# A change to a kernel

A Trainium2 kernel in raw Bass. Each change is traced through the code before it is run; then its result is given, and at the end why.

## The inputs

The reference program's inputs, by name, type and shape:

~~~text
x: float32 [6250, 128]
src: int32 [206250]
dst: int32 [206250]
edge_attr_16: float32 [206250, 16]
edge_attr_16_n2: float32 [206250, 16]
L0_gnn_weight: float32 [128, 128]
L0_gnn_bias: float32 [128]
L1_gnn_Wq: float32 [128, 64]
L1_gnn_Wang_k: float32 [128, 16]
L1_gnn_Wlin_k: float32 [128, 64]
L1_gnn_W1k: float32 [16, 64]
L1_gnn_b1k: float32 [64]
L1_gnn_W2k: float32 [64, 64]
L1_gnn_Wang_v: float32 [128, 16]
L1_gnn_Wlin_v: float32 [128, 128]
L1_gnn_W1v: float32 [16, 64]
L1_gnn_b1v: float32 [64]
L1_gnn_W2v: float32 [64, 128]
L1_gnn_Wdot: float32 [8, 8]
L1_gnn_Wout: float32 [128, 128]
~~~

## The kernel

This version passes the check below. Parts that the changes do not touch are left out, as marked.

~~~python
from contextlib import ExitStack
import math
import numpy as np
import concourse.bass as bass
from concourse import mybir
F32 = mybir.dt.float32
BF16 = mybir.dt.bfloat16
F16 = mybir.dt.float16
I32 = mybir.dt.int32
F8 = mybir.dt.float8e4
FR = mybir.dt.float32r
U8 = mybir.dt.uint8
# ... lines 13 to 152 left out
def find_crowded(nc, a, crowded, spent, coarse, node, node_half, rows_by, dst_short, NB, G):
    TILES = a["dst"].shape[1] // P
    with ExitStack() as ctx:
# ... lines 156 to 179 left out
        block = ctx.enter_context(nc.Block())
# ... lines 181 to 227 left out
def build_by_lists(nc, sem, a, T, flag, value, same_row, ident, dinv, first_edge, last_edge, has_edges, coarse, node,
# ... lines 229 to 245 left out
    with ExitStack() as ctx:
# ... lines 247 to 317 left out
        block = ctx.enter_context(nc.Block())
# ... lines 319 to 603 left out
def build_adjacency(nc, sem, a, src_s, T_flat, dt, parts, flag, value, q_first, same_row, ident, dinv, first_edge, last_edge,
# ... lines 605 to 614 left out
    with ExitStack() as ctx:
# ... lines 616 to 659 left out
        before = sb("before", [P, NB])
# ... lines 661 to 703 left out
        block = ctx.enter_context(nc.Block())
# ... lines 705 to 977 left out
def propagate(nc, l0, sem, a, T, flag, value, parts, q_first, ident, dinv, x_res, feats, by_block, NB, G):
# ... lines 979 to 999 left out
    with ExitStack() as ctx:
# ... lines 1001 to 1037 left out
        block = ctx.enter_context(nc.Block())
# ... lines 1039 to 1298 left out
def propagate_full(nc, l0, sem, a, T, flag, value, in_order, ident, dinv, x_res, feats, by_block, NB, halves):
# ... lines 1300 to 1308 left out
    with ExitStack() as ctx:
# ... lines 1310 to 1336 left out
        block = ctx.enter_context(nc.Block())
# ... lines 1338 to 1445 left out
                        nc.vector.tensor_tensor(S1[q % 2][:, 0:n, :],
                                                turned[q % 2][:, 0:n * P].rearrange("p (b d) -> p b d", d=D),
                                                U[:, b:b + n, :], ALU.add).then_inc(looped, 1)
                        dve.wait_ge(looped, k * NQ + q + 1)
                        last = nc.vector.tensor_tensor(U[:, b:b + n, :], S1[q % 2][:, 0:n, :],
                                                       dinv2[:, b:b + n].unsqueeze(2).to_broadcast([P, n, D]), ALU.mult)
                        if q == NQ - 1:
                            last.then_inc(u_ready, 1)
                in_hops(dve, hop)
                dve.wait_ge(s1_added, HOPS * NQ)
                dve.wait_ge(u_ready, HOPS + 1)
                nc.vector.reciprocal(dinv2[:], dinv[:]).then_inc(final, 1)
                dve.wait_ge(final, 1)
                nc.vector.scalar_tensor_tensor(out=U[:], in0=x_res[:], scalar=ALPHA * HOPS / (1.0 - ALPHA),
                                               in1=dinv2[:].unsqueeze(2).to_broadcast([P, NB, D]),
                                               op0=ALU.mult, op1=ALU.mult).then_inc(final, 1)
                dve.wait_ge(final, 2)
                nc.vector.tensor_tensor(feats[:], feats[:], U[:], ALU.add).then_inc(final, 1)
                dve.wait_ge(final, 3)
                dve.wait_ge(kept, 48)
                dve.wait_ge(w_in, 16 * (2 + H))
                nc.vector.tensor_tensor(x_res[:], x_res[:], l0["bias_row"][:].unsqueeze(1).to_broadcast([P, NB, D]),
                                        ALU.add).then_inc(biased, 1)
                dve.wait_ge(biased, 1)
            where(nc, dve, flag, value, body)
def first_layer(nc, l0, att, a, whole_sem, spent, NB, ident, x_res, feats, dinv, x1_table, q_out, q_place, q_table, G):
    Q = [(b, min(4, NB - b)) for b in range(0, NB, 4)]
    NQ = len(Q)
    with ExitStack() as ctx:
        def sb(name, shape, dt=F32):
            return ctx.enter_context(nc.sbuf_tensor(f"l0_{name}", shape, dt))
        def pair(name, shape):
            return [sb(f"{name}{s}", shape) for s in range(2)]
        def ps(name):
            return ctx.enter_context(nc.psum_tensor(f"l0_{name}", [P, 512], F32))
        def sem(name):
            held = ctx.enter_context(nc.semaphore(f"l0_{name}"))
            spent.append(held.num)
            return held
        wdot, mid_dst = l0["wdot"], l0["mid_dst"]
        w = sb("w", [D, D])
        wq_t = sb("wq_t", [DQ, D])
        eps = sb("eps", [P, 1])
        share = sb("share", [P, NB])
        f_t = pair("f_t", [D, 4, P])
        z = pair("z", [P, 4, D])
        stats = pair("stats", [P, 4, 6])
        mv = pair("mv", [P, 4, 2])
        sd = pair("sd", [P, 4])
        rs = pair("rs", [P, 4])
        x_t = pair("x_t", [D, 4, P])
        wqd = sb("wqd", [D, DQ])
        q_all = sb("q_all", [P, NB, DQ])
        middle = G // 2 * GE
        mid_low = sb("mid_low", [P, 1], I32)
        mid_high = sb("mid_high", [P, 1], I32)
        mid_ix = sb("mid_ix", [P, 1], I32)
        mid_q = sb("mid_q", [P, DQ])
        w_all_f = sb("w_all_f", [4 * EA, 4 * D])
        w_hi = sb("w_hi", [4 * EA, 4 * D], FR)
        w_lo = sb("w_lo", [4 * EA, 4 * D], FR)
        ones = sb("ones", [P, 2 * H])
        by_head = sb("by_head", [P, 2 * H])
        iota_i = sb("iota_i", [P, P], I32)
        stack, gate_w, wlin_k, wlin_v, b1 = att["stack"], att["gate_w"], att["wlin_k"], att["wlin_v"], att["b1"]
        w2k, w2v, head_sum, iota = att["w2k"], att["w2v"], att["head_sum"], att["iota"]
        f_ps = [ps("f_ps0"), ps("f_ps1")]
        y_ps = [ps("y_ps0"), ps("y_ps1")]
        x_ps = [ps("x_ps0"), ps("x_ps1")]
        q_ps = [ps("q_ps0"), ps("q_ps1")]
        w_in, const, q_ready = sem("w_in"), sem("const"), sem("q_ready")
        e_w_in, w_clear, w_cut, stacked = sem("e_w_in"), sem("w_clear"), sem("w_cut"), sem("stacked")
        gates_clear, keys_clear, heads, head_set = sem("gates_clear"), sem("keys_clear"), sem("heads"), sem("head_set")
        n_w = 16 * 13
        mid_set, mid_stored = sem("mid_set"), sem("mid_stored")
        mid_got = whole_sem("mid_got")
        shared = sem("shared")
        f_turned, f_copied, multiplied, summed = sem("f_turned"), sem("f_copied"), sem("multiplied"), sem("summed")
        measured, aggregated, rooted, inverted = sem("measured"), sem("aggregated"), sem("rooted"), sem("inverted")
        normalised, stored = sem("normalised"), sem("stored")
# ... lines 1526 to 1532 stand in the diff
        def cols(t, q):
            return t[:, 0:Q[q][1] * P].rearrange("p (j c) -> p j c", c=P)
        @block.sync
        def _(sp):
            sp.dma_start(w[:], a["w0_t"]).then_inc(w_in, 16)
            sp.dma_start(wq_t[:], a["wq_t"]).then_inc(w_in, 16)
            sp.wait_ge(w_clear, 1)
            for n, name in enumerate(("wang_k_t", "wang_v_t")):
                sp.dma_start(w_all_f[:, n * D:(n + 1) * D],
                             a[name].unsqueeze(0).to_broadcast([4, EA, D])).then_inc(e_w_in, 16)
            for n in range(2):
                for g in range(2):
                    at = 2 * D + n * D + g * HID
                    sp.dma_start(w_all_f[g * 2 * EA:(g + 1) * 2 * EA, at:at + HID],
                                 a["W1"][:, n * HID:(n + 1) * HID].unsqueeze(0).to_broadcast([2, EA, HID])
                                 ).then_inc(e_w_in, 16)
            for dst, name in ((wlin_k, "Wlin_k"), (wlin_v, "Wlin_v")):
                sp.dma_start(dst[:], a[name]).then_inc(e_w_in, 16)
            sp.wait_ge(keys_clear, 1)
            for g in range(2):
                sp.dma_start(w2k[g * HID:(g + 1) * HID, g * DQ:(g + 1) * DQ], a["W2k"]).then_inc(e_w_in, 16)
            sp.dma_start(w2v[:], a["W2v"].unsqueeze(0).to_broadcast([2, HID, D])).then_inc(e_w_in, 16)
            for n in range(2):
                sp.dma_start(b1[n][:], a["b1"][n * HID:(n + 1) * HID, :].unsqueeze(0).to_broadcast([2, HID, 1])
                             ).then_inc(e_w_in, 16)
            for q, (b, n) in enumerate(Q):
                if q == 4:
                    sp.wait_ge(w_cut, 2)
                    for part, cut in enumerate((w_hi, w_lo)):
                        sp.dma_start(stack[part:P:2, :].bitcast(F32), cut[:, 2 * D:4 * D].bitcast(F32)).then_inc(stacked, 16)
                    sp.wait_ge(gates_clear, 1)
                    for part, cut in enumerate((w_hi, w_lo)):
                        for g in range(2):
                            rows = slice(g * 2 * EA, (g + 1) * 2 * EA)
                            sp.dma_start(gate_w[g * 64 + part:(g + 1) * 64:2, g:4:2, :].bitcast(F32),
                                         cut[rows, 0:2 * D].rearrange("r (n d) -> r n d", d=D).bitcast(F32)).then_inc(stacked, 16)
                sp.wait_ge(normalised, q + 1)
                sp.dma_start(x1_table[b * P:(b + n) * P, :].rearrange("(j p) d -> p j d", p=P),
                             quad(x_res, q)).then_inc(stored, 16)
            sp.wait_ge(q_kept, NQ)
            sp.dma_start(q_table.rearrange("(b p) q -> p b q", p=P), q_all[:]).then_inc(q_tabled, 16)
            sp.wait_ge(mid_got, 16)
            sp.wait_ge(q_scattered, 16 * NB)
            sp.dma_start(q_out[1:2, :], mid_q[0:1, :]).then_inc(mid_stored, 16)
            sp.wait_ge(stored, 16 * NQ)
            sp.wait_ge(stacked, 96)
            sp.wait_ge(mid_stored, 16)
        @block.gpsimd
        def _(pool):
            nc.gpsimd.memset(eps[:], EPS).then_inc(const, 1)
            nc.gpsimd.memset(w_all_f[:], 0.0).then_inc(w_clear, 1)
            nc.gpsimd.memset(w2k[:], 0.0).then_inc(keys_clear, 1)
            nc.gpsimd.memset(gate_w[:].bitcast(F32), 0.0).then_inc(gates_clear, 1)
            nc.gpsimd.iota(iota_i[:], [[1, P]], base=0, channel_multiplier=0).then_inc(head_set, 1)
            nc.gpsimd.memset(ones[:], 1.0).then_inc(heads, 1)
            nc.gpsimd.memset(head_sum[:], 0.0).then_inc(heads, 1)
            pool.wait_ge(heads, 2)
            nc.gpsimd.affine_select(out=by_head[:], in_=ones[:], compare_op=ALU.is_ge, fill=0.0, base=0,
                                    pattern=[[-(DQ // H), 2 * H]], channel_multiplier=1).then_inc(heads, 1)
            pool.wait_ge(heads, 3)
            for p in range(4):
                nc.gpsimd.affine_select(out=head_sum[:, p, p * 2 * H:(p + 1) * 2 * H], in_=by_head[:],
                                        compare_op=ALU.is_ge, fill=0.0, base=DQ // H - 1,
                                        pattern=[[DQ // H, 2 * H]], channel_multiplier=-1).then_inc(head_set, 1)
            for q, (b0, n) in enumerate(Q):
                pool.wait_ge(q_kept, q + 1)
                for b in range(b0, b0 + n):
                    if b == NB - 2:
                        pool.wait_ge(mid_set, 3)
                        pool.wait_ge(q_tabled, 16)
                        nc.gpsimd.indirect_dma_start(
                            mid_q[:], None, q_table,
                            bass.IndirectOffsetOnAxis(ap=mid_ix[:, 0:1], axis=0)).then_inc(mid_got, 16)
                    nc.gpsimd.indirect_dma_start(
                        q_out, bass.IndirectOffsetOnAxis(ap=q_place[:, b:b + 1], axis=0),
                        q_all[:, b, :], None).then_inc(q_scattered, 16)
        @block.tensor
        def _(pe):
            def turn(q):
                if q >= 2:
                    pe.wait_ge(f_copied, q - 1)
                for j in range(Q[q][1]):
                    tr = nc.tensor.transpose(f_ps[q % 2][:, j * P:(j + 1) * P], feats[:, Q[q][0] + j, :], ident[:])
                tr.then_inc(f_turned, 1)
            def multiply(q):
                pe.wait_ge(f_copied, q + 1)
                if q >= 2:
                    pe.wait_ge(summed, q - 1)
                for j in range(Q[q][1]):
                    mm = nc.tensor.matmul(y_ps[q % 2][:, j * D:(j + 1) * D], f_t[q % 2][:, j, :], w[:], start=True, stop=True)
                mm.then_inc(multiplied, 1)
            def turn_x(q):
                pe.wait_ge(normalised, q + 1)
                if q >= 2:
                    pe.wait_ge(x_copied, q - 1)
                for j in range(Q[q][1]):
                    tr = nc.tensor.transpose(x_ps[q % 2][:, j * P:(j + 1) * P], x_res[:, Q[q][0] + j, :], ident[:])
                tr.then_inc(x_turned, 1)
            def queries(q):
                pe.wait_ge(x_copied, q + 1)
                if q == 0:
                    pe.wait_ge(q_ready, 1)
                if q >= 2:
                    pe.wait_ge(q_kept, q - 1)
                for j in range(Q[q][1]):
                    mm = nc.tensor.matmul(q_ps[q % 2][:, j * DQ:(j + 1) * DQ], x_t[q % 2][:, j, :], wqd[:],
                                          start=True, stop=True)
                mm.then_inc(q_done, 1)
            for q in range(2):
                turn(q)
            pe.wait_ge(w_in, 32)
            nc.tensor.matmul(q_ps[1][:, 0:DQ], wq_t[:], wdot[:], start=True, stop=True).then_inc(q_done, 1)
            for q in range(NQ + 2):
                if q < NQ:
                    multiply(q)
                if q + 2 < NQ:
                    turn(q + 2)
                if q >= 2:
                    turn_x(q - 2)
                    queries(q - 2)
        @block.scalar
        def _(act):
            def copy_f(q):
                act.wait_ge(f_turned, q + 1)
                if q >= 2:
                    act.wait_ge(multiplied, q - 1)
                nc.scalar.copy(f_t[q % 2][:, 0:Q[q][1], :], cols(f_ps[q % 2], q)).then_inc(f_copied, 1)
            def root(q):
                n = Q[q][1]
                act.wait_ge(aggregated, q + 1)
                nc.scalar.activation(sd[q % 2][:, 0:n], mv[q % 2][:, 0:n, 1], ACT.Sqrt, bias=eps[:, 0:1]).then_inc(rooted, 1)
            def copy_x(q):
                act.wait_ge(x_turned, q + 1)
                if q >= 2:
                    act.wait_ge(q_done, q)
                nc.scalar.copy(x_t[q % 2][:, 0:Q[q][1], :], cols(x_ps[q % 2], q)).then_inc(x_copied, 1)
            def keep_q(q):
                n = Q[q][1]
                act.wait_ge(q_done, q + 2)
                nc.scalar.copy(quad(q_all, q), q_ps[q % 2][:, 0:n * DQ].rearrange("p (j c) -> p j c", c=DQ)).then_inc(q_kept, 1)
            act.wait_ge(const, 1)
            for q in range(2):
                copy_f(q)
            act.wait_ge(q_done, 1)
            nc.scalar.copy(wqd[:], q_ps[1][:, 0:DQ]).then_inc(q_ready, 1)
            for q in range(NQ + 2):
                if q + 2 < NQ:
# ... lines 1680 to 1690 left out
        def _(dve):
# ... lines 1692 to 1722 left out
            for q in range(NQ + 1):
# ... lines 1724 to 1727 left out
                if q == 2:
                    dve.wait_ge(w_cut, 1)
                    nc.vector.tensor_tensor(w_lo[:], w_all_f[:], w_hi[:].bitcast(F32), ALU.subtract).then_inc(w_cut, 1)
                    dve.wait_ge(head_set, 1)
# ... lines 1732 to 1740 left out
def locate_edges(nc, a, spent, ident, dinv, first_edge, last_edge, has_edges, by_place, dinv_s, src_s, fpos, q_place, row_first,
# ... lines 1742 to 1745 left out
    with ExitStack() as ctx:
# ... lines 1747 to 1773 left out
        ordered = [sb(f"ordered{n}", [NB, P]) for n in range(2)]
# ... lines 1775 to 1794 left out
        block = ctx.enter_context(nc.Block())
# ... lines 1796 to 1936 left out
    late = (quads // 2 - 1, quads // 2, quads - 1)
    return [q for q in range(quads) if q not in late] + list(late)
def part_of(q):
    return min(quad_order(49).index(q) // 2, PART_COUNT - 1)
def row_block(row_parts, b):
    return (row_parts[0], b) if b < row_parts[0].shape[1] else (row_parts[1], b - row_parts[0].shape[1])
def edge_attention(nc, att, feats, a, whole_sem, spent, parts, x1_table, src_ix, q_first, same_row, neg_table, keep_table, sums_table, ident,
                   fpos, end_x, end_ix, row_first, need, row_parts, G):
    N = G // 2
    BATCH = 4
    before = list(spent)
    spent.clear()
    NBATCH = -(-N // BATCH)
    LAG = 7
    VR = 8
    XR = 3
    K = 2 * GT
    with ExitStack() as ctx:
        def sb(name, shape, dt=F32):
            return ctx.enter_context(nc.sbuf_tensor(f"e_{name}", shape, dt))
        def pair(name, shape, dt=F32):
            return [sb(f"{name}{s}", shape, dt) for s in range(2)]
        def sem(name):
            held = ctx.enter_context(nc.semaphore(f"e_{name}"))
            spent.append(held.num)
            return held
        def sems(name):
            return [sem(f"{name}0"), sem(f"{name}1")]
        stack, gate_w, wlin_k, wlin_v, b1 = att["stack"], att["gate_w"], att["wlin_k"], att["wlin_v"], att["b1"]
        w2k, w2v, head_sum, iota = att["w2k"], att["w2v"], att["head_sum"], att["iota"]
        free = 0
        def of_feats(blocks):
            nonlocal free
            free += blocks
            return feats[:, free - blocks:free, :]
        x_rows = [of_feats(K) for s in range(XR)]
        q_rows = pair("q_rows", [P, GT, 2, DQ])
        sh = pair("sh", [P, GE], FR)
        ea = pair("ea", [P, GE], FR)
        same = pair("same", [P, GE])
        x_t = pair("x_t", [P, 2, GE])
        q_t = [of_feats(GT).rearrange("p k d -> p (k d)") for s in range(2)]
        x_gk = [of_feats(K).rearrange("p (g t) d -> p g (t d)", g=2) for s in range(2)]
        x_gv = sb("x_gv", [P, VR, 2, GE])
        hid_k = pair("hid_k", [P, GE])
        hid_v = sb("hid_v", [P, VR, GE])
        rkq = sb("rkq", [P, GE])
        prod = pair("prod", [P, GE])
        neg = pair("neg", [P, 2 * P + 1])
        keep = pair("keep", [P, 2 * P + 1])
        top = sb("top", [P, 2 * P])
        most = sb("most", [P, 2 * P])
        drop = sb("drop", [P, 2 * P])
        weight = sb("weight", [P, 2 * P])
        lsum = sb("lsum", [P, 2 * P])
        w_t = pair("w_t", [P, BATCH * K * H])
        ml_t = pair("ml_t", [P, BATCH * K * 2 * H])
        lw = sb("lw", [P, K * H, D // H])
        weighted = pair("weighted", [P, K, D])
        spot = pair("spot", [P, K, P])
        out_rows = pair("out_rows", [P, K, ROW])
        turn_ps = ctx.enter_context(nc.psum_tensor("e_turn_ps", [P, 2, GE], F32))
        ring_ps = [ctx.enter_context(nc.psum_tensor(f"e_ring_ps{s}", [P, 2, GE], F32)) for s in range(2)]
        q_ps = ctx.enter_context(nc.psum_tensor("e_q_ps", [P, GE], F32))
        score_ps = ctx.enter_context(nc.psum_tensor("e_score_ps", [P, 2 * P + K], F32))
        const, cleared = sem("const"), sem("cleared")
        by_pair = fpos[:, 0:G * GT].rearrange("p (g i t) -> p i g t", g=2, t=GT)
        x_got = [whole_sem(f"x_got{s}") for s in range(XR)]
        sh_in = sems("sh_in")
        ea_in = sems("ea_in")
        q_in = sems("q_in")
        same_in = sems("same_in")
        p_xt, p_gk, p_gv, p_hid, p_q = sem("p_xt"), sem("p_gk"), sem("p_gv"), sem("p_hid"), sem("p_q")
        p_lk, p_rk, p_score = sem("p_lk"), sem("p_rk"), sem("p_score")
        p_lv, p_rv, p_seg, p_wt = sem("p_lv"), sem("p_rv"), sem("p_seg"), sem("p_wt")
        a_xt, a_hid, a_exp, a_wt, a_out, a_rows = (sem("a_xt"), sem("a_hid"), sem("a_exp"), sem("a_wt"), sem("a_out"),
                                                   sem("a_rows"))
        v_gk, v_gv, v_q, v_rkq, v_prod = sem("v_gk"), sem("v_gv"), sem("v_q"), sem("v_rkq"), sem("v_prod")
        v_spot, v_lw, v_weighted = sem("v_spot"), sem("v_lw"), sem("v_weighted")
        v_top, v_most, v_drop, v_lsum = sem("v_top"), sem("v_most"), sem("v_drop"), sem("v_lsum")
# ... lines 2017 to 2023 stand in the diff
            return 0 <= i < N
        def chain_at(i):
            n, p = divmod(i - BATCH, BATCH)
            return n if p == 0 and 0 <= n < NBATCH else None
        def scored_by(n):
            return min((n + 1) * BATCH, N)
        def place(i, n):
            return 5 * i + n if i < N else 5 * N + 2 * (i - N) + n
        ITERATIONS = range(-1, N + LAG + 1)
        @block.sync
        def _(sp):
            clear_spent(sp, before)
            def load(i):
                s = i % 2
                cols = [slice(group(i, g) * GE, (group(i, g) + 1) * GE) for g in range(2)]
                if i >= 2:
                    sp.wait_ge(p_gv, i - 1)
                for g in range(2):
                    sp.dma_start(sh[s][g * 64:(g + 1) * 64, :].bitcast(F32),
                                 parts["sh"][:, cols[g]].unsqueeze(1).to_broadcast([2 * EA, 2, GE])).then_inc(sh_in[s], 16)
                if i >= 2:
                    sp.wait_ge(p_hid, 2 * (i - 1))
                for g in range(2):
                    sp.dma_start(ea[s][g * 64:(g + 1) * 64, :].bitcast(F32),
                                 parts["ea"][:, cols[g]].unsqueeze(1).to_broadcast([2 * EA, 2, GE])).then_inc(ea_in[s], 16)
                if i >= 2:
                    sp.wait_ge(p_q, i - 1)
                sp.dma_start(q_rows[s][:].rearrange("p t g q -> p (t g q)"),
                             q_first[i * 2 * GE:(i + 1) * 2 * GE, :].rearrange("(p x) q -> p (x q)", x=2 * GT)).then_inc(q_in[s], 16)
                if i >= 2:
                    sp.wait_ge(v_q, i - 1)
                for g in range(2):
                    sp.dma_start(same[s][g * 64:(g + 1) * 64, :],
                                 same_row[:, cols[g]].to_broadcast([64, GE])).then_inc(same_in[s], 16)
            def load_flags(n):
                s = n % 2
                rows = slice(n * 2 * K, (n + 1) * 2 * K)
                if n >= 2:
                    sp.wait_ge(v_most, n - 1)
                    sp.wait_ge(v_lsum, n - 1)
                for dst, table in ((neg, neg_table), (keep, keep_table)):
                    sp.dma_start(dst[s][:, 0:2 * P],
                                 table[rows, :].unsqueeze(1).to_broadcast([2 * K, H, 2 * P])).then_inc(flag_in[s], 16)
            def store(j):
                sp.wait_ge(a_out, 2 * j + 2)
                sp.wait_ge(a_rows, j + 1)
                sp.dma_start(sums_table[j * 2 * GE:(j + 1) * 2 * GE, :].rearrange("(e k) r -> e (k r)", k=K),
                             out_rows[j % 2][:].rearrange("e k r -> e (k r)")).then_inc(stored[j % 2], 16)
            def see_landed(j):
                sp.wait_ge(stored[j % 2], 16 * (j // 2 + 1))
                sp.sem_inc(landed, 1)
            load(0)
            load(1)
            sp.wait_ge(cleared, 1)
            for j in range(N - 2 * LAG, N):
                sp.dma_start(sums_table[j * 2 * GE:(j + 1) * 2 * GE, :].rearrange("(e k) r -> e (k r)", k=K),
                             out_rows[0][:].rearrange("e k r -> e (k r)")).then_inc(cleared, 16)
            sp.wait_ge(cleared, 1 + 16 * 2 * LAG)
            sp.sem_inc(landed, 1)
            for i in ITERATIONS:
                if on(i - LAG - 1):
                    store(i - LAG - 1)
                if on(i - LAG - 2):
                    see_landed(i - LAG - 2)
                if i >= 0 and i % BATCH == 0 and i // BATCH < NBATCH:
                    load_flags(i // BATCH)
                if i >= 0 and on(i + 2):
                    load(i + 2)
            see_landed(N - 1)
            sp.wait_ge(landed, N + 1)
        @block.gpsimd
        def _(pool):
            nc.gpsimd.memset(q_t[1][:, GE - 1:GE], 0.0).then_inc(const, 1)
            for s in range(2):
                nc.gpsimd.memset(neg[s][:, 2 * P:2 * P + 1], -BIG).then_inc(const, 1)
                nc.gpsimd.memset(keep[s][:, 2 * P:2 * P + 1], 0.0).then_inc(const, 1)
            for i in range(N):
                if i >= XR:
                    pool.wait_ge(p_xt, 2 * (i - XR + 1))
                for g in range(2):
# ... lines 2104 to 2435 left out
                    keys(i)
                if chain_at(i) is not None:
                    find_most(chain_at(i))
def last_layer(nc, feats, a, whole_sem, spent, sums_table, link_row, x1_table, ident, row_parts, row_first, end_row, end_out, has_edges, end_x, out,
               NB, nodes, G):
    N = G // 2
    TILES = G * GT
    K = 2 * GT
    HALF = N // 2
    EVEN = HALF - HALF % 16
    assert 0 < EVEN < HALF
    B = end_row.shape[1]
    W = B * P
    PART = HALF * GT
    NODE_QUADS = [(b, min(4, NB - b)) for b in range(0, NB, 4)]
    END_QUADS = [(b, min(4, B - b)) for b in range(0, B, 4)]
    NQ, EQ = len(NODE_QUADS), len(END_QUADS)
    UNITS = [NODE_QUADS[q] for q in quad_order(NB)] + END_QUADS
    NU = NQ + EQ
    with ExitStack() as ctx:
        def sb(name, shape, dt=F32):
            return ctx.enter_context(nc.sbuf_tensor(f"o_{name}", shape, dt))
        def ps(name):
            return [ctx.enter_context(nc.psum_tensor(f"o_{name}{n}", [P, 512], F32)) for n in range(2)]
        def sem(name):
            return ctx.enter_context(nc.semaphore(f"o_{name}"))
        def pair(name, shape):
            return [sb(f"{name}{s}", shape) for s in range(2)]
        spare = feats.rearrange("p b d -> p (b d)")
        held = row_parts[1].shape[1] * ROW
        def of_feats(*shape):
            nonlocal held
            size = math.prod(shape)
            held += size
            names = "abc"[:len(shape)]
            return spare[:, held - size:held].rearrange(f"p ({' '.join(names)}) -> p {' '.join(names)}",
                                                        **dict(zip(names, shape)))
        ends = sb("ends", [P, B, ROW])
        x_nodes = sb("x_nodes", [P, NB, D])
        x_ends = sb("x_ends", [P, B, D])
        heads = sb("heads", [P, 2, K, ROW])
        next_rows = sb("next_rows", [P, B, ROW])
        f_t = [of_feats(4, P) for s in range(2)]
        z = [of_feats(4, D) for s in range(2)]
        link = sb("link", [P, TILES + 1])
        apart = sb("apart", [H, TILES + 1])
        sums = sb("sums", [P, W + 1])
        top = sb("top", [H, TILES])
        drop = sb("drop", [H, TILES])
        most = sb("most", [H, W + 1])
        dens = sb("dens", [H, TILES])
        run_dens = sb("run_dens", [H, W + 1])
        ones = sb("ones", [H, D])
        spread = sb("spread", [H, D])
        peak = sb("peak", [P, B, H])
        fall = sb("fall", [P, 2, B, H])
        own, past = sb("own", [P, B, H]), sb("past", [P, B, H])
        inverse = sb("inverse", [P, NB, H])
        share = sb("share", [P, NB, H])
        w = sb("w", [D, D])
        eps = sb("eps", [P, 1])
        stats = pair("stats", [P, 4, 6])
        mv = pair("mv", [P, 4, 2])
        sd = pair("sd", [P, 4])
        rs = pair("rs", [P, 4])
        off = pair("off", [P, 4])
        sum_ps, head_ps, f_ps, y_ps = ps("sum_ps"), ps("head_ps"), ps("f_ps"), ps("y_ps")
        spread_ps = sum_ps + head_ps
        got = [whole_sem(f"part_got{p}") for p in range(PART_COUNT)]
        ends_got = whole_sem("ends_got")
        patched = whole_sem("patched")
        link_in, dens_turned, normalised, stored = sem("link_in"), sem("dens_turned"), sem("normalised"), sem("stored")
        prepared, shared = sem("prepared"), sem("shared")
        heads_in, x_in, w_in, const = sem("heads_in"), sem("x_in"), sem("w_in"), sem("const")
        most_turned, sums_turned = sem("most_turned"), sem("sums_turned")
        tops_kept, dens_kept, sums_kept = sem("tops_kept"), sem("dens_kept"), sem("sums_kept")
        split, steps, fell, spread_done, scaled, scanned = (sem("split"), sem("steps"), sem("fell"), sem("spread_done"), sem("scaled"),
                                                            sem("scanned"))
        f_turned, f_copied, multiplied = sem("f_turned"), sem("f_copied"), sem("multiplied")
        fallen, chained, exped = sem("fallen"), sem("chained"), sem("exped")
# ... lines 2516 to 2522 stand in the diff
            g, half = sets[n]
            at = (g * N + half * HALF) * GT
            return t[0:rows_, at:at + PART].rearrange("c (p t) -> c t p", t=GT)
        def by_part(bank, rows_):
            return bank[0:rows_, 0:PART].rearrange("c (t p) -> c t p", t=GT)
        def got_all(p):
            return 16 * sum(n for b, n in NODE_QUADS if part_of(b // 4) == p)
        def unit(u):
            b, n = UNITS[u]
            if u >= NQ:
                return ends, b, end_x, x_ends, b, n
            rows, at = row_block(row_parts, b)
            return rows, at, x_nodes, x_nodes, b, n
        @block.sync
        def _(sp):
            clear_spent(sp, spent)
            by_pair = sums_table.rearrange("(h p r) c -> p h (r c)", h=2, p=HALF)[:, :, 0:K * ROW]
            for p0, p1 in ((0, EVEN), (EVEN, HALF)):
                sp.dma_start(heads[p0:p1, :, :, :].rearrange("p h k r -> p h (k r)"),
                             by_pair[p0:p1, :, :]).then_inc(heads_in, 16)
            sp.dma_start(w[:], a["Wout"]).then_inc(w_in, 16)
            sp.dma_start(link[:, 1:TILES + 1], link_row[:, 0:TILES].to_broadcast([P, TILES])).then_inc(link_in, 16)
            sp.dma_start(x_nodes[:], x1_table.rearrange("(p b) d -> p b d", b=NB)).then_inc(x_in, 16)
            for u, (b, n) in enumerate(UNITS[0:NQ]):
                sp.wait_ge(normalised, u + 1)
                whole = min(n, nodes // P - b)
                if whole > 0:
                    sp.dma_start(out[b * P:(b + whole) * P, :].rearrange("(j p) d -> p j d", p=P),
                                 x_nodes[:, b:b + whole, :]).then_inc(stored, 16)
                if whole < n and nodes > (b + whole) * P:
                    sp.dma_start(out[(b + whole) * P:nodes, :],
                                 x_nodes[0:nodes - (b + whole) * P, b + whole, :]).then_inc(stored, 16)
            sp.wait_ge(stored, n_stored)
        @block.gpsimd
        def _(pool):
            nc.gpsimd.memset(ones[:], 1.0).then_inc(const, 1)
            nc.gpsimd.memset(sums[:, TILES:W + 1], 0.0).then_inc(const, 1)
            nc.gpsimd.memset(run_dens[:, TILES:W + 1], 0.0).then_inc(const, 1)
            nc.gpsimd.memset(most[:, TILES:W + 1], -BIG).then_inc(const, 1)
            pool.wait_ge(const, 4)
            per = D // H
            nc.gpsimd.affine_select(out=spread[:], in_=ones[:], compare_op=ALU.is_ge, fill=0.0, base=0,
                                    pattern=[[1, D]], channel_multiplier=-per).then_inc(const, 1)
            pool.wait_ge(const, 5)
            nc.gpsimd.affine_select(out=spread[:], in_=spread[:], compare_op=ALU.is_ge, fill=0.0, base=per - 1,
                                    pattern=[[-1, D]], channel_multiplier=per).then_inc(const, 1)
            nc.gpsimd.memset(eps[:], EPS).then_inc(const, 1)
            def gather_ends(b0, b1):
                for b in range(b0, b1):
                    nc.gpsimd.indirect_dma_start(
                        ends[:, b, :], None, sums_table,
                        bass.IndirectOffsetOnAxis(ap=end_row[:, b:b + 1], axis=0)).then_inc(ends_got, 16)
            def gather_late():
                for q in quad_order(NB)[-LATE_QUADS:]:
                    b0, n = NODE_QUADS[q]
                    for b in range(b0, b0 + n):
                        part, at = row_block(row_parts, b)
                        nc.gpsimd.indirect_dma_start(
                            part[:, at, :], None, sums_table,
                            bass.IndirectOffsetOnAxis(ap=row_first[:, b:b + 1], axis=0)).then_inc(got[part_of(q)], 16)
            for u in range(NQ):
                rows, first_block, _, _, b, n = unit(u)
                at = slice(first_block, first_block + n)
                pool.wait_ge(shared, u + 1)
                nc.gpsimd.tensor_tensor(rows[:, at, 0:D].rearrange("p b (h c) -> p b h c", h=H),
                                        rows[:, at, 0:D].rearrange("p b (h c) -> p b h c", h=H),
                                        share[:, b:b + n, :].unsqueeze(3).to_broadcast([P, n, H, D // H]), ALU.mult).then_inc(prepared, 1)
                if u == 1:
                    gather_late()
                if u == 3:
                    gather_ends(0, B)
            pool.wait_ge(stored, n_stored)
            for u in range(NQ, NU):
                b0, n = UNITS[u]
                pool.wait_ge(normalised, u + 1)
                for b in range(b0, b0 + n):
                    nc.gpsimd.indirect_dma_start(
                        out, bass.IndirectOffsetOnAxis(ap=end_out[:, b:b + 1], axis=0),
                        x_ends[:, b, :], None).then_inc(patched, 16)
            pool.wait_ge(patched, 16 * B)
# ... lines 2603 to 2907 left out
~~~

## The check

Each version is built for the chip and then run in the instruction-level simulator with its race detector on. The run must end, and the outputs must be finite and agree with the reference within bounds. A version can fail by a data race, a semaphore race, a deadlock, NaN or inf, wrong values, a read of memory that it has not written, or a refusal by the build. The simulator fills memory that was never written with NaN and refuses most reads of bytes that still belong to an earlier tile.

## Change 1, to the kernel above

~~~diff
--- before.py
+++ after.py
@@ -1526,7 +1526,7 @@
         x_turned, x_copied, q_done, q_kept, q_tabled = (sem("x_turned"), sem("x_copied"), sem("q_done"), sem("q_kept"),
                                                         sem("q_tabled"))
         q_scattered = whole_sem("q_scattered")
-        block = ctx.enter_context(nc.Block())
+        block = ctx.enter_context(nc.Block(no_gpsimd_drain=True))
         def quad(t, q):
             b, n = Q[q]
             return t[:, b:b + n, :]
@@ -2017,7 +2017,7 @@
         flag_in, stored = sems("flag_in"), sems("stored")
         landed, end_got = sem("landed"), whole_sem("end_got")
         part_got = [whole_sem(f"part_got{p}") for p in range(PART_COUNT)]
-        block = ctx.enter_context(nc.Block())
+        block = ctx.enter_context(nc.Block(no_gpsimd_drain=True))
         def group(i, g):
             return g * N + i
         def on(i):
@@ -2516,7 +2516,7 @@
         back, back_heads, rows_kept = sem("back"), sem("back_heads"), sem("rows_kept")
         measured, aggregated, rooted, inverted, centred = (sem("measured"), sem("aggregated"), sem("rooted"), sem("inverted"),
                                                            sem("centred"))
-        block = ctx.enter_context(nc.Block())
+        block = ctx.enter_context(nc.Block(no_gpsimd_drain=True))
         sets = [(g, half) for g in range(2) for half in range(2)]
         n_stored = 16 * sum((b < nodes // P) + (b <= nodes // P < b + n and nodes % P > 0) for b, n in NODE_QUADS)
         def in_order(t, rows_, n):
~~~

### Trace

1. Hunk 1 gives the `first_layer` block `no_gpsimd_drain=True`. Hunk 2 does so for `edge_attention`, and hunk 3 for `last_layer`. No buffer, bank, index, increment or wait changes. By its name, the argument removes a drain of the Pool engine where each block ends. Whatever Pool leaves unfinished must then be closed by a semaphore or by the rest of the block's exit.

2. First, Pool's DMAs in `first_layer`. Each block b scatters `q_all[:, b, :]` into `q_out` with `.then_inc(q_scattered, 16)`. With NB = 49, the size `part_of` uses, NQ is 13 and the total is 784. Quad 0 issues b = 0 to 3 after `q_kept` 1, quad 6 issues b = 24 to 27 after `q_kept` 7, and the last issues b = 48 after `q_kept` 13. Can one be in flight when the block closes? Sync executes `sp.wait_ge(q_scattered, 16 * NB)`, which needs all 784, and the full count means landed data.

3. At b = NB - 2 = 47 the gather into `mid_q` adds 16 to `mid_got`. Sync waits `mid_got` 16, then stores `mid_q` and waits `mid_stored` 16. Both the read of `q_table` and the write of `mid_q` are finished before Sync leaves.

4. Pool's compute there: `eps` gives `const` 1, which Scalar waits for. `w_clear` 1, `keys_clear` 1 and `gates_clear` 1 are waited by Sync. The `ones` and `head_sum` memsets are met by `pool.wait_ge(heads, 2)`, and `by_head` by `pool.wait_ge(heads, 3)`. The iota has `dve.wait_ge(head_set, 1)`.

5. The four `affine_select` writes of `head_sum` take `head_set` from 1 to 5. Does anything wait for 5? No printed line does. Vector's lines after its wait on 1, and parts of Scalar's loop, are left out. `head_sum` is handed on through `att`, and `edge_attention` starts with `clear_spent(sp, before)`, which covers `head_set`. Were nothing at the exit to order these writes, the clear would be exposed.

6. How far apart are they? The four selects are issued before Pool's first `pool.wait_ge(q_kept, 1)`, with 49 scatters behind them, and Sync leaves only after all of those have landed. Scatter descriptors are made by Q7 cores, the same cores that execute the selects. That makes an overlap in time remote, but issue order alone proves no completion: the Trainium skill warns that consecutive Pool instructions are not a barrier between cores, and that a sequencer action can precede an engine instruction's completion. This stays open on the printed lines; what remains is whether the block's exit barrier still collects Pool's compute, which those lines do not state.

7. `edge_attention`: the printed Pool code memsets `q_t[1]`, `neg` and `keep`, five increments on `const`, then gathers into `x_rows` paced by `p_xt`. For i = 3 it waits `p_xt` 2, and for the last trip 2(N - 3). The gathers and their waits are left out. PE turns every `x_rows` pair, and a correct turn needs `x_got`, so a wait on the last gather is plausible but not visible. `part_got` and `end_got` also have their consumers in left-out lines. Sync does close its own stores with `sp.wait_ge(landed, N + 1)`.

8. `last_layer`: the late gathers count on `got`, and the end gathers on `ends_got`; `row_parts` and `ends` are inputs of later units. Each unit's `tensor_tensor` raises `prepared`, which gates the normalising of that unit; Sync waits `normalised` u + 1 for u = 0 to NQ - 1. The deciding waits on Vector and PE are left out. Before patching, Pool waits `stored` n_stored. It then scatters B blocks and ends with `pool.wait_ge(patched, 16 * B)`, so its final output writes have landed without a drain.

9. Could the dropped drain deadlock a count? No wait value changes, and no increment is removed from the printed code. No operand or space changes either.

10. Every Pool DMA whose waits are printed is closed by a full count. The riskiest access is the `head_sum` select, followed by its read in the next block and the clear of `head_set`. Its closest cover is `sp.wait_ge(q_scattered, 16 * NB)` plus the block's remaining exit barrier, which is not proof. The forecast is a pass with real doubt; a failure would most likely be a race on `head_sum` or on the cleared `head_set`.

Verdict before the run: it passes the check (chance of passing: 64 in 100).

### Result

The version failed with a semaphore race.

~~~text
SemaphoreRace: SP (I-27661) clears semaphore 207:l0_head_set from 5 to 0 but is not ordered after these increments of it, which may then land after it:
  Pool (I-26752) (incremented it to 2)
  Pool (I-26753) (incremented it to 3)
  Pool (I-26754) (incremented it to 4)
  Pool (I-26755) (incremented it to 5)
~~~

## Trying a fix

Step 5 found this fault. Pool's 2 to 5 on `l0_head_set` are the four `affine_select` increments, and SP's clear from 5 to 0 is in `clear_spent(sp, before)`. Hunk 1 removed their ordering. Sync needs a wait for 5 before leaving `first_layer`, since Sync performs the clear.

~~~diff
--- before.py
+++ after.py
@@ -1577,4 +1577,5 @@
             sp.wait_ge(stored, 16 * NQ)
             sp.wait_ge(stacked, 96)
+            sp.wait_ge(head_set, 5)
             sp.wait_ge(mid_stored, 16)
         @block.gpsimd
~~~

The iota and four selects supply exactly 5, and none depends on Sync's exit, so the wait should end. It orders every listed increment before the clear and, with the block's exit barrier, the `head_sum` writes before the next block. The doubt is a second fault: the five `const` increments in `edge_attention` have their consumers in left-out lines and may be exposed by hunk 2 in the same way. Chance of passing: 82 in 100.

The patched version passed the check.

The run confirms that the wait for 5 closes the reported race with all three hunks kept; the patched version was not run on a chip. The patch cures the fault and gives up no part of the change, only Sync's freedom to leave before the selects complete. That the reported clear is the one in `clear_spent(sp, before)` rests on left-out lines. The feared fault on `const` in `edge_attention` did not show.

## Why change 1 failed

The deciding rule comes from the message: a clear must be ordered after every earlier increment of the semaphore. Before the change, the block's Pool drain supplied that order.

Whether a chip would be harmed is unclear. The Trainium skill's GPSIMD reference says consecutive Pool instructions are no barrier between Q7 cores, so later scatters do not prove the selects complete. A late increment would leave a cleared semaphore nonzero. Yet 49 scatters stand between, and the case was not run on a chip.

The trace in hindsight. Step 5 found the place: "Does anything wait for 5? No printed line does". The error was in how steps 6 and 10 weighed it. They took the 49 scatters and "the block's remaining exit barrier" as probable cover, though step 6 itself said that issue order proves no completion. The assumption was that a block end without the drain still collects Pool's compute. `q_scattered` counts the scatters and says nothing about the selects. Step 6 also called the cores that make the scatter descriptors "the same cores that execute the selects". By the Trainium skill's GPSIMD reference a pair of Q7 cores makes the descriptors, while a compute instruction goes to all eight, so the scatters tell still less about the other six.

Step 8 looked at Pool's DMAs and `prepared` in `last_layer` but not at `const` there. Pool waits for 4 and then 5, while the second `affine_select` and the `eps` memset raise it to 6 and 7 with no printed wait. No printed line clears it either, and the patched version passes with hunk 3 in place. The counts in steps 2 and 3 hold.

To carry over. When a block loses its Pool drain, compare, for each semaphore that Pool increments and a later block clears, the last value reached with the highest value whose wait is ordered before the clear. Where the wait falls short, each increment left over needs another wait or an explicit drain that orders it before the clear. For Pool compute that Pool has neither waited for nor drained, Pool instructions or DMAs merely issued later, and the DMAs' counts, do not give that order.
